# A change to a kernel

A Trainium2 kernel in Tile. Each change is traced through the code before it is run; then its result is given, and at the end why.

## The reference

~~~python
import numpy as np
import jax
import jax.numpy as jnp
def _softmax(x, axis=-1):
    return jax.nn.softmax(x, axis=axis)
def _gelu(x):
    return jax.nn.gelu(x, approximate=True)
def _silu(x):
    return jax.nn.silu(x)
def _sigmoid(x):
    return jax.nn.sigmoid(x)
def _layernorm(x, axis=-1, eps=1e-05):
    m = jnp.mean(x, axis=axis, keepdims=True)
    v = jnp.var(x, axis=axis, keepdims=True)
    return (x - m) / jnp.sqrt(v + eps)
def _scatter_add(tgt, idx, src, axis=0):
    return tgt.at[idx].add(src)
def _segment_sum(src, seg, n):
    return jax.ops.segment_sum(src, seg, n)
kernel_name = 'mk_pixart_seq_d1_seqx_r4_8f379d'
def setup_inputs(seed: int=0):
    np.random.seed(seed)
    _w = jnp.asarray
    def _rec_inputs():
        import jax
        import jax.numpy as jnp
        _rk = jax.random.key(seed)
        x = -0.0003929 + 0.9999 * jax.random.normal(jax.random.fold_in(_rk, 1), (8, 512, 256), jnp.float32)
        _lenS = 512 - jax.random.randint(jax.random.fold_in(_rk, 7), (8,), 0, max(1, 512 // 4) + 1, jnp.int32)
        _lenS2 = 64 - jax.random.randint(jax.random.fold_in(_rk, 8), (8,), 0, max(1, 64 // 4) + 1, jnp.int32)
        cond_1024 = 0.00782532 + 1.00527 * jax.random.normal(jax.random.fold_in(_rk, 11), (8, 256), jnp.float32)
        _ctx_1024P = jax.random.normal(jax.random.fold_in(_rk, 12), (8, 16, 256), jnp.float32)
        _ctx_1024c = jax.random.dirichlet(jax.random.fold_in(_rk, 512), 0.3 * jnp.ones((16,), jnp.float32), (8, 64))
        _ctx_1024t = jnp.einsum('bsk,bkd->bsd', _ctx_1024c, _ctx_1024P)
        _ctx_1024t = _ctx_1024t * jax.lax.rsqrt(jnp.mean(jnp.square(_ctx_1024t)) + 1e-12) * 0.953939
        ctx_1024 = -0.000761806 + 0.999296 * (_ctx_1024t + 0.3 * jax.random.normal(jax.random.fold_in(_rk, 612), (8, 64, 256), jnp.float32))
        return (x, cond_1024, ctx_1024)
    x, cond_1024, ctx_1024 = _rec_inputs()
    def _L0_xcond_setup():
        import jax, jax.numpy as jnp
        import numpy as np
        H = 256
        RH = 2 * H
        E = 3
        B, T, P = (8, 512, 64)
        LN_EPS = 1e-05
        def _layer_norm(x, gamma, beta):
            mu = jnp.mean(x, axis=-1, keepdims=True)
            var = jnp.mean(jnp.square(x - mu), axis=-1, keepdims=True)
            return (x - mu) * jax.lax.rsqrt(var + LN_EPS) * gamma + beta
        key = jax.random.key(seed)
        ks = jax.random.split(key, 24)
        s = lambda fan_in: 1.0 / np.sqrt(fan_in)
        inp = {'mix_hidden_states': jax.random.normal(ks[0], (B, T, H), jnp.float32), 'global_anchor': jax.random.normal(ks[1], (B, H), jnp.float32), 'prototype_bank': jax.random.normal(ks[2], (B, P, H), jnp.float32), 'ln_gamma': jnp.ones((H,), jnp.float32), 'ln_beta': jnp.zeros((H,), jnp.float32), 'Wq': jax.random.normal(ks[3], (H, H), jnp.float32) * s(H), 'Wk': jax.random.normal(ks[4], (H, H), jnp.float32) * s(H), 'Wv': jax.random.normal(ks[5], (H, H), jnp.float32) * s(H), 'router_W': jax.random.normal(ks[6], (3 * H, E), jnp.float32) * s(3 * H), 'router_b': jnp.zeros((E,), jnp.float32), 'e_w1': jax.random.normal(ks[7], (E, 3 * H, RH), jnp.float32) * s(3 * H), 'e_b1': jnp.zeros((E, RH), jnp.float32), 'e_w2': jax.random.normal(ks[8], (E, RH, H), jnp.float32) * s(RH), 'e_b2': jnp.zeros((E, H), jnp.float32), 'gate_w1': jax.random.normal(ks[9], (3 * H, H), jnp.float32) * s(3 * H), 'gate_b1': jnp.zeros((H,), jnp.float32), 'gate_w2': jax.random.normal(ks[10], (H, H), jnp.float32) * s(H), 'gate_b2': jnp.zeros((H,), jnp.float32), 'out_w': jax.random.normal(ks[11], (H, H), jnp.float32) * s(H), 'out_b': jnp.zeros((H,), jnp.float32)}
        return inp
    _L0_xcond_all = _L0_xcond_setup()
    _L0_xcond_in = {k: v for k, v in _L0_xcond_all.items() if k in ('ln_gamma', 'ln_beta', 'Wq', 'Wk', 'Wv', 'router_W', 'router_b', 'e_w1', 'e_b1', 'e_w2', 'e_b2', 'gate_w1', 'gate_b1', 'gate_w2', 'gate_b2', 'out_w', 'out_b')}
    del _L0_xcond_all
    return {'x': x, 'cond_1024': cond_1024, 'ctx_1024': ctx_1024, 'L0_xcond_ln_gamma': _L0_xcond_in['ln_gamma'], 'L0_xcond_ln_beta': _L0_xcond_in['ln_beta'], 'L0_xcond_Wq': _L0_xcond_in['Wq'], 'L0_xcond_Wk': _L0_xcond_in['Wk'], 'L0_xcond_Wv': _L0_xcond_in['Wv'], 'L0_xcond_router_W': _L0_xcond_in['router_W'], 'L0_xcond_router_b': _L0_xcond_in['router_b'], 'L0_xcond_e_w1': _L0_xcond_in['e_w1'], 'L0_xcond_e_b1': _L0_xcond_in['e_b1'], 'L0_xcond_e_w2': _L0_xcond_in['e_w2'], 'L0_xcond_e_b2': _L0_xcond_in['e_b2'], 'L0_xcond_gate_w1': _L0_xcond_in['gate_w1'], 'L0_xcond_gate_b1': _L0_xcond_in['gate_b1'], 'L0_xcond_gate_w2': _L0_xcond_in['gate_w2'], 'L0_xcond_gate_b2': _L0_xcond_in['gate_b2'], 'L0_xcond_out_w': _L0_xcond_in['out_w'], 'L0_xcond_out_b': _L0_xcond_in['out_b']}
def reference(x, cond_1024, ctx_1024, L0_xcond_ln_gamma, L0_xcond_ln_beta, L0_xcond_Wq, L0_xcond_Wk, L0_xcond_Wv, L0_xcond_router_W, L0_xcond_router_b, L0_xcond_e_w1, L0_xcond_e_b1, L0_xcond_e_w2, L0_xcond_e_b2, L0_xcond_gate_w1, L0_xcond_gate_b1, L0_xcond_gate_w2, L0_xcond_gate_b2, L0_xcond_out_w, L0_xcond_out_b):
    import jax
    import jax.numpy as jnp
    def _L0_xcond_ref(mix_hidden_states, global_anchor, prototype_bank, ln_gamma, ln_beta, Wq, Wk, Wv, router_W, router_b, e_w1, e_b1, e_w2, e_b2, gate_w1, gate_b1, gate_w2, gate_b2, out_w, out_b):
        import jax, jax.numpy as jnp
        import numpy as np
        H = 256
        RH = 2 * H
        E = 3
        B, T, P = (8, 512, 64)
        LN_EPS = 1e-05
        def _layer_norm(x, gamma, beta):
            mu = jnp.mean(x, axis=-1, keepdims=True)
            var = jnp.mean(jnp.square(x - mu), axis=-1, keepdims=True)
            return (x - mu) * jax.lax.rsqrt(var + LN_EPS) * gamma + beta
        x = mix_hidden_states
        nx = _layer_norm(x, ln_gamma, ln_beta)
        q = nx @ Wq
        k = prototype_bank @ Wk
        v = prototype_bank @ Wv
        scores = jnp.einsum('bth,bph->btp', q, k) * H ** (-0.5)
        weights = jax.nn.softmax(scores, axis=-1)
        evidence = jnp.einsum('btp,bph->bth', weights, v)
        anchor = jnp.broadcast_to(global_anchor[:, None, :], nx.shape)
        combined = jnp.concatenate([nx, evidence, anchor], axis=-1)
        router_logits = combined @ router_W + router_b
        router_probs = jax.nn.softmax(router_logits, axis=-1)
        h = jax.nn.silu(jnp.einsum('btc,ecr->bter', combined, e_w1) + e_b1)
        expert_out = jnp.einsum('bter,erh->bteh', h, e_w2) + e_b2
        routed = jnp.sum(expert_out * router_probs[..., None], axis=-2)
        g = jax.nn.sigmoid(jax.nn.silu(combined @ gate_w1 + gate_b1) @ gate_w2 + gate_b2)
        refined_delta = g * (routed @ out_w + out_b)
        return x + refined_delta
    x = _L0_xcond_ref(x, cond_1024, ctx_1024, L0_xcond_ln_gamma, L0_xcond_ln_beta, L0_xcond_Wq, L0_xcond_Wk, L0_xcond_Wv, L0_xcond_router_W, L0_xcond_router_b, L0_xcond_e_w1, L0_xcond_e_b1, L0_xcond_e_w2, L0_xcond_e_b2, L0_xcond_gate_w1, L0_xcond_gate_b1, L0_xcond_gate_w2, L0_xcond_gate_b2, L0_xcond_out_w, L0_xcond_out_b)
    return x
_drawn_inputs = setup_inputs
def setup_inputs(seed=0):
    import zlib
    import numpy as np
    out = dict(_drawn_inputs(seed))
    spreads = {'L0_xcond_ln_gamma': (1.0, 0.2),
     'L0_xcond_ln_beta': (0.0, 0.622),
     'L0_xcond_router_b': (0.0, 0.8),
     'L0_xcond_e_b1': (0.0, 0.41),
     'L0_xcond_e_b2': (0.0, 0.1),
     'L0_xcond_gate_b1': (0.0, 0.8),
     'L0_xcond_gate_b2': (0.0, 0.8),
     'L0_xcond_out_b': (0.0, 0.1)}
    factors = {}
    for name, (base, spread) in spreads.items():
        noise = np.random.default_rng([zlib.crc32(name.encode()), seed]).standard_normal(out[name].shape)
        drawn = base * np.exp(spread * noise) if base else spread * noise
        out[name] = jnp.asarray(drawn.astype(out[name].dtype))
    for name, factor in factors.items():
        out[name] = (out[name] * factor).astype(out[name].dtype)
    return out
~~~

## The kernel

This version passes the check below. Parts that the changes do not touch are left out, as marked.

~~~python
from contextlib import ExitStack
import concourse.bass as bass
import concourse.tile as tile
from concourse import mybir
from concourse.masks import make_identity
from concourse._compat import with_exitstack
F32 = mybir.dt.float32
AF = mybir.ActivationFunctionType
ALU = mybir.AluOpType
AX = mybir.AxisListType
PSUM = bass.MemoryType.PSUM
@with_exitstack
# ... lines 13 to 36 left out
):
    nc = tc.nc
    P = 128
    B, T, H = x.shape
    CT = context.shape[1]
    E, C3, RH = e_w1.shape
    KH = H // P
    NT = T // P
    RC = RH // P
# ... lines 46 to 49 left out
    ED = E - 1
    NP = B // 2
    LN_EPS = 1e-5
    SCALE = float(H) ** -0.5
    const = ctx.enter_context(tc.tile_pool(name="const", bufs=1))
    dram = ctx.enter_context(tc.tile_pool(name="dram", bufs=2, space=bass.MemoryType.DRAM))
    setup = ctx.enter_context(tc.tile_pool(name="setup", bufs=2))
    xpool = ctx.enter_context(tc.tile_pool(name="xpool", bufs=2))
    npool = ctx.enter_context(tc.tile_pool(name="npool", bufs=2))
    work = ctx.enter_context(tc.tile_pool(name="work", bufs=2))
    hpool = ctx.enter_context(tc.tile_pool(name="hpool", bufs=1))
# ... lines 61 to 63 left out
    def bank(i, name):
        ps = psum.tile([P, 512], F32, tag=f"b{i}", name=name)
        bank_of[ps.name] = i
        return ps
    def spares(*banks):
        spare[:] = banks
    def misc(name):
# ... lines 71 to 78 stand in the diff
    behind_t = const.tile([P, 1], F32, tag="behind_t", name="behind_t")
    def gpsimd_behind(column):
        nc.gpsimd.tensor_copy(behind_t, column)
# ... lines 82 to 84 left out
    TB = 32
    NH = T // 2
    NJ = NH // TB
    SIDES = [(i, h) for i in range(2) for h in range(2)]
# ... lines 89 to 92 left out
        lo = h * NH + a * P
# ... lines 94 to 102 left out
    def load_x_blocks(b):
        S["xb", b] = xpool.tile([P, KH, T], F32, tag="xb", name=f"xb_{b}")
        load_blocks([S["xb", b][:, k, :] for k in range(KH)], x[b], 5 if b == B - 2 else 0)
    def rows_of(w):
# ... lines 107 to 126 stand in the diff
    rw, rw2, m0, rw_all, gamma_all = (
        scr[:, NL : NL + 3 * KH * E].rearrange("p (k e) -> p k e", e=E),
        scr[:, NL + P : NL + P + KH * TB].rearrange("p (k e) -> p k e", e=TB),
        scr[:, NL + 2 * P : NL + 2 * P + KH * B],
# ... lines 131 to 141 left out
    for src, n in (
        (e_b1.rearrange("e (c p) -> (e c) p", p=P), NE),
        (gate_b1.rearrange("(c p) -> c p", p=P), KH),
        (ln_gamma.rearrange("(c p) -> c p", p=P), KH),
        (ln_beta.rearrange("(c p) -> c p", p=P), KH),
        (gate_b2.rearrange("(c p) -> c p", p=P), KH),
# ... lines 148 to 168 left out
    S1, S2, S4 = range(3)
    def load_first(g, part):
        src, n = (e_w1[g], RH) if g < E else (gate_w1, H)
        lo = part * KH
# ... lines 173 to 178 left out
        src = e_w1[g] if g < E else gate_w1
        nc.sync.dma_start(wa[g], rows_of(src[anchor, :]))
    def combine(a, sums, add):
        (a11, a12), (a21, a22) = a
        s1, s2, s4 = sums
# ... lines 184 to 209 left out
    QB = 32
# ... lines 211 to 229 left out
        for _ in range(n):
# ... lines 231 to 272 left out
        ps = bank(1, "ps_kq").rearrange("p (m n) -> p m n", n=H)
# ... lines 274 to 282 left out
        ps = bank(1 - m, f"ps_m_{m}")
# ... lines 284 to 290 left out
        first = m0[:, m * B : (m + 1) * B]
# ... lines 292 to 299 left out
        ps = bank(1, "ps_rb")
# ... lines 301 to 309 left out
        dst = rrow.rearrange("e (i j) -> e j i", i=2)
        src = ps[:ED, :B].rearrange("e (j i) -> e j i", i=2)
        nc.scalar.activation(dst, src, AF.Identity, bias=rb_c[:, 0:1])
# ... lines 313 to 323 left out
    def spread_router_bias():
        for i in range(2):
            nc.gpsimd.dma_start(
                rbias[row_half(i), :, :].rearrange("p j e -> p (j e)"),
                rbd[i].rearrange("j e -> (j e)").partition_broadcast(CT),
            )
# ... lines 330 to 343 stand in the diff
    abias = const.tile([P, NCH, B], F32, tag="abias", name="abias")
    ar = {}
    def turned(ps, rows_of_k, weights, first):
        for k in range(KH):
            w = weights[:, k, :].rearrange("p (c i f) -> p i c f", i=P // QB, f=QB)
            for i in range(P // QB):
                dst = ps[i * QB : (i + 1) * QB, first : first + weights.shape[2] // (P // QB)]
# ... lines 351 to 355 left out
        ps = bank(3, "ps_ar_e")[:, : KH * QB]
# ... lines 357 to 360 left out
        ps = bank(7, "ps_ar")
# ... lines 362 to 364 left out
        blocks = work.tile([P, KH, T], F32, tag="xg", name="ar_blocks", bufs=1)[:, 0, :]
# ... lines 366 to 370 left out
    def anchor_columns(g):
        n = RC if g < E else KH
        cs = slice(g * RC, g * RC + n)
        nc.vector.tensor_tensor(
            abias[:, cs, :],
            ar[g].rearrange("p (c b) -> p c b", b=QB)[:, :, :B],
            b1_c[:, cs].unsqueeze(2).to_broadcast([P, n, B]),
            ALU.add,
# ... lines 379 to 384 stand in the diff
    ow_sb = const.tile([P, KH, H], F32, tag="ow_sb", name="ow_sb")
    gw2_sb = const.tile([P, KH, H], F32, tag="gw2_sb", name="gw2_sb")
    gw2s = const.tile([P, 3, P], F32, tag="gw2s", name="gw2s")
    w2 = {}
    def load_blocks(dst, src, halved=0):
        for k, plane in enumerate(dst):
            for i in range(P // TB):
                lo = k * P + i * TB
                n = NH if k * (P // TB) + i < halved else T
                for t in range(0, T, n):
                    nc.sync.dma_start(
                        plane[i * TB : (i + 1) * TB, t : t + n].rearrange("r (j c) -> r j c", c=TB),
# ... lines 397 to 412 stand in the diff
        if u == 0:
            w2["T"] = [
                work.tile([P, T], F32, tag="r22", name="w2T_0", bufs=1),
                work.tile([P, 2, NJ, TB], F32, tag="w", name="w2T_1", bufs=1).rearrange(
# ... lines 417 to 423 left out
    def second_layer(u):
        e, i = u // 2, 2 * (u % 2)
        ps = bank((4, 6, 7, 3)[u % 4], f"ps_w2o_{u}")
        for d in range(2):
            for k in range(KH):
                c = k * H + d * P
                nc.tensor.matmul(
                    ps[:, d * H : (d + 1) * H], w2["T"][u % 2][:, c : c + P], ow_sb[:, k, :],
                    start=(k == 0), stop=(k == KH - 1),
                )
        c = e * RC + i
# ... lines 435 to 440 stand in the diff
            [[a[:, :, k, i, :] for k in range(2)] for i in range(2)],
            [w2s[:, s, e * RC // 2 : (e + 1) * RC // 2, :] for s in (S1, S2, S4)],
# ... lines 443 to 451 left out
    S = {}
# ... lines 453 to 502 left out
        sums = lg[:, 2, a * NT : (a + 1) * NT]
# ... lines 504 to 524 left out
        xg = work.tile([P, KH, T], F32, tag="xg", name=f"xg_{b}", bufs=1)
# ... lines 526 to 528 left out
        xg = S.pop(("xg", b))
# ... lines 530 to 534 left out
    def combine_x(j, engine, ts=range(4)):
        b11, b21, b12, b22 = (S["nxT", 2 * j + i][:, k, :] for i in range(2) for k in range(KH))
        if 0 in ts:
            S["T", j] = work.tile([P, 3, T], F32, tag="T", name=f"T_{j}", bufs=1)
        t1, t2, t4 = (S["T", j][:, i, :] for i in range(3))
        t3 = b12
        for i, (dst, p, q) in enumerate(((t1, b12, b11), (t2, b22, t1), (t3, b22, b12), (t4, b21, t2))):
# ... lines 542 to 544 left out
        ps = misc(f"ps_s_{j}")
# ... lines 546 to 557 left out
        ps = S.pop(("ps_s", j))
# ... lines 559 to 636 left out
    def spread_probabilities(j):
        n = E * NJ
        prT = work.tile([P, TB], F32, tag="prT", name=f"prT_{j}", bufs=1)
        nc.vector.transpose(prT, pr)
        pd = dram.tile([len(SIDES), E * NH], F32, tag="pd", name=f"pd_{j}")
        for q, (i, h) in enumerate(SIDES):
# ... lines 643 to 654 stand in the diff
        if ("vw", j) not in S and j > JS:
            S["vw", j] = w1[:, KH, :]
        elif ("vw", j) not in S:
            S["vw", j] = work.tile([P, R0 + ED], F32, tag="vw", name=f"vw_{j}", bufs=1)
        n0, n1 = (g * RH, (g + 1) * RH) if g < E else (G0, R0 + ED)
        vw = S["vw", j][:, n0:n1]
        ps = misc(f"ps_vw_{j}_{g}")[:, : n1 - n0]
# ... lines 662 to 676 left out
    JS = NP - 2
# ... lines 678 to 711 left out
        ((b11, b12), (b21, b22)), ts = block_columns(part)
        t1, t2, t4 = (t.rearrange("p k b c -> p k (b c)") if len(t.shape) > 3 else t for t in ts)
        dst, p, m = ((t1, b12, b11), (t2, b22, t1), (b12, b22, b12), (t4, b21, t2))[n]
# ... lines 715 to 717 left out
    def late_product(part, n, ps, start=False):
        ((b11, b12), (b21, b22)), ts = block_columns(part)
        t1, t2, t4 = (t.rearrange("p k b c -> p k (b c)") if len(t.shape) > 3 else t for t in ts)
# ... lines 721 to 724 left out
        first, second = S["vw", JS], w1[:, KH, :]
# ... lines 726 to 755 left out
    U, Z, Y = {}, {}, {}
    last_half, finished = {}, {}
    def product(ps, lhsT, rhs, start=False):
        return nc.tensor.matmul(ps, lhsT, rhs, start=start, stop=True, skip_group_check=not start)
# ... lines 760 to 783 left out
    def silu(j, n, i, d, src=None):
        c = 2 * GROUPS[n] + d
        h = chunk(n, i, d)
        nc.scalar.activation(
            h, h if src is None else src, AF.Silu, bias=abias[:, c, 2 * j + i : 2 * j + i + 1]
        )
    def add(n, i, d, part):
        h = chunk(n, i, d)
# ... lines 792 to 797 stand in the diff
        return nx_operands(j, n, which)[1:]
    def nx_operands(j, n, which):
# ... lines 800 to 802 left out
        def a(k, d):
            return w1[:, k, (c + d) * P : (c + d + 1) * P]
        dst, lhsT, rhs = {
            1: (U, a(0, 0), A[:, 0, :]),
            2: (Y, a(1, 0), A[:, 1, :]),
            3: (Z, ws[:, S4, q, :], Bx[:, 1, :]),
            4: (U, a(1, 1), T_[:, 2, :]),
            5: (Z, ws[:, S1, q, :], T_[:, 0, :]),
# ... lines 811 to 816 left out
    def weigh_chunk(j, m, i, d):
        q = GROUPS[m]
        if d is None:
            b12 = hidden(j, q, 0, 1)
# ... lines 821 to 827 stand in the diff
            for step in steps.get(point, ()):
                step()
        for i in range(2):
            for k in range(KH):
                S["hg", i, k] = hpool.tile([P, T], F32, tag=f"hg{i}{k}", name=f"hg_{2 * j + i}_{k}")
# ... lines 833 to 849 left out
    SLOTS = (
# ... lines 851 to 905 left out
        "P3.6 P4.6 | df.5 s01.5 w00.6",
        "P3.4 P4.4 | s01.6 a10.6",
    )
# ... lines 909 to 915 stand in the diff
        "U.2": 1, "Y.3": 3, "Y.1": 2, "U.3": 0, "Z.3": 4, "U.4": 5, "Y.4": 2, "U.6": 3,
        "Z.6": 6, "U.5": 1, "Z.5": 4, "Z.4": 7, "Y.5": 2, "Y.6": 0,
    }
    ORDER_3 = (
# ... lines 920 to 945 left out
        "P4.6t/0 P4.4b/1 df.6 P4.6t/1 P4.3b/0 U.6/0 w11.6 P4.3b/1 U.6/1 V.4/0 df.3 P4.5t/1 "
        "s01.3 V.4/1 P4.4t/0 w11.4 P4.6b/0 s01.5 P4.4t/1 P4.6b/1 w01.3 "
    )
    LATE_3 = (
# ... lines 950 to 955 stand in the diff
        "I2.2": 1, "I3.1": 3, "Z.5": 0, "Y.1": 2, "U.5": 5, "Y.2": 6, "Z.4": 0, "X.1": 2,
# ... lines 957 to 959 left out
    SLOTS_0 = (
# ... lines 961 to 999 left out
        "U.3 P2.4 | w10.2",
        "P3.4 P5.6 | w11.2 a00.4",
        "P7.6 Z.6 | a10.4 s00.4",
        "P7.4 P2.6 | w01.2 s10.4 w11.3",
# ... lines 1004 to 1010 stand in the diff
        "P4.4 P3.6 | a11.5 s01.3 w11.6",
        "U.6 V.6 | s00.5 w01.3",
        "P4.6 V.5 | s11.5 lg0.3 w00.5",
        "U.5 P3.5 | w11.5",
        "P4.5 P4.6 | lg1.0 lg1.1",
        "P3.5 P4.4 | s01.6 lg1.2 lg1.3",
# ... lines 1017 to 1030 stand in the diff
        "Y.6": 4, "Z.6": 5, "Y.5": 6, "Z.5": 0,
    }
    def half_layers(j):
        slots, late, home = (SLOTS, LATE, HOME) if j else (SLOTS_0, LATE_0, HOME_0)
# ... lines 1035 to 1061 left out
        b0 = 2 * j + 2
# ... lines 1063 to 1092 left out
        def step(token):
# ... lines 1094 to 1127 left out
            elif kind == "s01":
                silu(j, n, 0, 1, U[n])
                read_bank(U[n])
# ... lines 1131 to 1139 stand in the diff
                half(token, k)
            for token in steps.split():
                step(token)
# ... lines 1143 to 1148 left out
    TOP, BOTTOM = row_half(0), row_half(1)
    LOW, HIGH = slice(0, NH), slice(NH, T)
    def inner_tiles():
        first, second = (xpool.tile([P, NT, H], F32, tag="x", name=f"inner_{i}") for i in range(2))
        first, second = (t.rearrange("p t h -> p (t h)") for t in (first, second))
# ... lines 1154 to 1168 left out
        add = nc.vector.tensor_tensor
        for p, step in steps:
# ... lines 1171 to 1195 left out
        x2, x3 = (S["nxT", 2 * j + i][:, 1, :] if ("nxT", 2 * j + i) in S else None for i in range(2))
        c1, c2, c3 = S["in"]
        sub = lambda dst, p, q: nc.vector.tensor_tensor(dst, p, q, ALU.subtract)
        todo = {
            "x1": lambda: nc.scalar.copy(c2[TOP, LOW], x2[BOTTOM, HIGH]),
            "x2": lambda: nc.scalar.copy(c1[BOTTOM, LOW], c1[TOP, HIGH]),
            "x3": lambda: nc.scalar.copy(c1[BOTTOM, HIGH], c2[TOP, HIGH]),
            "x4": lambda: nc.scalar.copy(c3[TOP], x3[BOTTOM, HIGH]),
            "d1": lambda: sub(c1[TOP, LOW], x2[TOP, HIGH], x2[TOP, LOW]),
# ... lines 1205 to 1212 left out
        for step in steps:
# ... lines 1214 to 1218 left out
        def a(v):
            q = 2 * m + v
            return w1[:, 1, 2 * q * P : (2 * q + 1) * P] if p == 2 else ws[:, S4, q, :]
# ... lines 1222 to 1231 left out
    def last_half_layers(j):
# ... lines 1233 to 1245 left out
        banks = {"U.0": U[0], "Z.0": Z[0], "Y.0": Y[0]}
# ... lines 1247 to 1250 left out
        def read(key):
            read_bank(banks[key])
            return banks[key]
# ... lines 1254 to 1288 left out
        def quarters(p, m):
            return S["h", p - 2, m].rearrange("p r (a t) -> p (r a) t", t=NH)
        def step(token):
# ... lines 1292 to 1327 left out
            elif kind[0] == "a":
                role = {"a00": "Y", "a11": "U", "a10": "Z"}[kind]
                add(n, int(kind[1]), int(kind[2]), read(f"{role}.{n}"))
            else:
# ... lines 1332 to 1340 stand in the diff
    gate_sums = {}
    def gate_differences(j, steps=range(4)):
        (b11, b12), (b21, b22) = [[S["hg", i, k] for i in range(2)] for k in range(2)]
        if 0 in steps:
            gate_sums[j] = [
                work.tile([P, T], F32, tag=tag, name=f"g_{name}_{j}", bufs=n)
                for name, tag, n in (("t2", "r21", 1), ("t3", "yb", 2), ("t4", "yb", 2))
            ]
        t2, t3, t4 = gate_sums[j]
        todo = ((b12, b12, b11), (t2, b22, b12), (t3, t2, b11), (t4, b21, t2))
        for n in steps:
            dst, p, m = todo[n]
# ... lines 1353 to 1358 stand in the diff
        hg = [[S["hg", i, k] for i in range(2)] for k in range(2)]
        (b11, b12), (b21, b22) = hg
        gw = [[gw2_sb[:, k, i * P : (i + 1) * P] for k in range(2)] for i in range(2)]
        def scratch_x(tag):
            return work.tile([P, T], F32, tag=tag, name=f"g_{tag}_{j}", bufs=1)
        def gate(k, i, src, part=None):
            if part is not None:
                nc.vector.tensor_tensor(hg[k][i], src, part, ALU.add)
                src = hg[k][i]
            nc.scalar.activation(hg[k][i], src, AF.Sigmoid, bias=gb2_c[:, k : k + 1])
        t2, t3, t4 = gate_sums.pop(j)
        g1, g2, g22 = scratch_x("r11"), scratch_x("r12"), scratch_x("r22")
# ... lines 1371 to 1377 stand in the diff
        run("first")
        spares(6, 7, 4)
        product(y, gw[0][1], b21, start=True)
        product(u, gw2s[:, S2, :], t2)
# ... lines 1382 to 1388 left out
        run("values")
        product(u, gw[1][0], t3)
        gate(1, 1, g22, u)
        run("begin")
# ... lines 1393 to 1399 stand in the diff
            for q in range(NQ):
# ... lines 1401 to 1406 stand in the diff
                d, p, m = (
                    S["h", ii, e].rearrange("p (q k) t -> p q k t", k=2)[:, :, kk, :]
                    for kk, ii in ((k, i), (k2, i2), (k3, i3))
                )
                nc.vector.tensor_tensor(d, p, m, ALU.subtract)
# ... lines 1412 to 1423 stand in the diff
            nc.vector.tensor_tensor(r, r, ps, ALU.add)
        def store(yb, i, row, ts, queues):
            rows_out = out[2 * j + row, ts, :].rearrange("(j r) c -> r j c", r=TB)
            for m in range(P // TB):
                lo = i * P + m * TB
                queues[m % len(queues)].dma_start(
                    rows_out[:, :, lo : lo + TB],
# ... lines 1431 to 1442 stand in the diff
            nc.vector.transpose(yb, xb)
            nc.vector.tensor_tensor(r, r, S["hg", row, i], ALU.mult)
            nc.vector.tensor_tensor(r, r, yb, ALU.add)
        def gated(ps, i, row, ts):
            g = S["hg", row, i][:, ts]
            nc.vector.tensor_tensor(g, ps, g, ALU.mult)
            return g
        def finish_late(r, ps, i, row):
            g = gated(ps, i, row, slice(0, T))
# ... lines 1452 to 1457 stand in the diff
        ug = u
        u, y, z = (bank(i, f"ps_{n}2_{j}") for i, n in ((1, "u"), (3, "y"), (5, "z")))
        experts(u, lambda q: a(q, 0, 0), 0, 0, start=True)
        product(ug, gw[1][1], t4)
        gate(1, 0, ug)
        keep(r11, u)
# ... lines 1464 to 1490 stand in the diff
            rest = work.tile([P, 2, NT, P], F32, tag="xg", name="rest", bufs=1)
            for n, part in enumerate((S["hg", 0, 0], r)):
                pt = misc(f"pt_rest_{n}")
                for t in range(NT):
                    ts = slice(t * P, (t + 1) * P)
# ... lines 1496 to 1512 left out
        rest = turn_rest(r11)
# ... lines 1514 to 1518 left out
        y = work.tile([P, NT, P], F32, tag="yb", name="y_rows")
        for t in range(NT):
            finish_rows(y[:, t, :], rest, tokens[t], t, nc.sync if t % 2 else nc.scalar)
    with tc.manual_schedule(engines=None):
# ... lines 1523 to 1528 left out
        for dst, src in late_rows:
# ... lines 1530 to 1606 left out
        late = []
        for j in range(NP):
            within, between = {}, {}
            def put(where, n, step, *args):
                where.setdefault(n, []).append(lambda: step(*args))
# ... lines 1612 to 1631 left out
            elif j == JS:
                first, second, third, fourth = late_values(1, (6, 5, 7))
                put(within, 1, first)
                put(within, 5, second)
                put(within, 6, lambda third=third: third()())
                put(within, 7, fourth)
# ... lines 1638 to 1645 stand in the diff
                    put(between, "third", inner_weights, ((3, 3), (3, 4)))
                    put(between, "P1", inner_x, j + 1, ("x1",))
                put(between, "begin", transpose_blocks, b0)
# ... lines 1649 to 1673 stand in the diff
                    put(between, "P5", lambda: late[0]())
                put(between, "P7", softmax, j + 1)
                if j + 1 < JS:
# ... lines 1677 to 1686 stand in the diff
_INS = ["x", "cond_1024", "ctx_1024"] + [
    "L0_xcond_" + n
# ... lines 1689 to 1714 left out
~~~

## The check

Each version is built for the chip and then run in the instruction-level simulator with its race detector on. The run must end, and the outputs must be finite and agree with the reference within bounds. A version can fail by a data race, a semaphore race, a deadlock, NaN or inf, wrong values, a read of memory that it has not written, or a refusal by the build. The simulator fills memory that was never written with NaN and refuses most reads of bytes that still belong to an earlier tile. Tile gives a tile its slot at its first write; tiles of one tag take their slots in the order in which the code first writes them, while other ready work may be reordered; a deadlock over slots is found when the kernel is built.

## Change 1, to the kernel above

~~~diff
--- before.py
+++ after.py
@@ -71,8 +71,8 @@
         spare.append(spare.pop(0))
         return bank(spare[-1], name)
     spares(4, 6, 7, 5)
-    def h_tile(i, g, name):
-        return hpool.tile([P, RC, T], F32, tag=f"h{i}{g}", name=name)
+    def h_tile(i, name):
+        return hpool.tile([P, E, RC, T], F32, tag=f"h{i}", name=name)
     ident = const.tile([P, P], F32, tag="ident", name="ident")
     eps_t = const.tile([P, 1], F32, tag="eps_t", name="eps_t")
     warm_t = const.tile([P, 1], F32, tag="warm_t", name="warm_t")
@@ -107,20 +107,21 @@
         return w.rearrange("(k p) n -> p k n", p=P)
     NX = B * CT // P
     HK = KH * RH
-    def scratch(i, g, name):
-        return h_tile(i, g, name).rearrange("p r t -> p (r t)")
+    scr_tiles = [h_tile(i, f"scr_{i}") for i in range(2)]
+    def scratch(i, g):
+        return scr_tiles[i][:, g].rearrange("p r t -> p (r t)")
     def by_k(flat, n):
         return flat.rearrange("p (k n) -> p k n", n=n)
-    scr = scratch(1, 2, "scr_ctx")
+    scr = scratch(1, 2)
     ctx_sb, ctxT = by_k(scr[:, :HK], H), by_k(scr[:, HK:], B * CT)
-    scr = scratch(1, 1, "scr_w")
+    scr = scratch(1, 1)
     wk_sb, wq_sb, wqT, wv_sb = (by_k(scr[:, i * KH * H : (i + 1) * KH * H], H) for i in range(4))
-    scr = scratch(0, 2, "scr_k")
+    scr = scratch(0, 2)
     wkT, wkqT = (by_k(scr[:, i * KH * H : (i + 1) * KH * H], H) for i in range(2))
     rrow = scr[:ED, HK : HK + B]
-    scr = scratch(0, 0, "scr_wa0")
+    scr = scratch(0, 0)
     wa = {0: by_k(scr[:, :HK], RH), E: by_k(scr[:, HK : HK + KH * H], H)}
-    scr = scratch(1, 0, "scr_small")
+    scr = scratch(1, 0)
     rows = scr[:, P : 2 * P]
     zeros = nc.const_aps.tensor(0.0, [P, P])
     NL = 2 * P + H
@@ -330,14 +331,14 @@
     def store_router_rows(j):
         S["vrd", j] = dram.tile([2, ED, CT], F32, tag="vrd", name=f"vrd_{j}")
         for i in range(2):
-            nc.gpsimd.dma_start(
+            (nc.sync if j else nc.gpsimd).dma_start(
                 S["vrd", j][i].rearrange("e c -> c e"), S["vw", j][row_half(i), R0:]
             )
     def spread_router_rows(j):
         vrd = S.pop(("vrd", j))
         S["vr", j] = work.tile([P, ED, 2, TB], F32, tag="vr", name=f"vr_{j}", bufs=1)
         for i in range(2):
-            nc.gpsimd.dma_start(
+            (nc.sync if j else nc.gpsimd).dma_start(
                 S["vr", j][row_half(i), :, :, :].rearrange("p e g c -> p (e g c)"),
                 vrd[i].rearrange("e c -> (e c)").partition_broadcast(CT),
             )
@@ -379,6 +380,8 @@
         )
     w2o = const.tile([P, NE, H], F32, tag="w2o", name="w2o")
     w2s = const.tile([P, 3, NE // 2, P], F32, tag="w2s", name="w2s")
+    HC = P // 2
+    wsub = const.tile([P, 2, 3, E, HC], F32, tag="wsub", name="wsub")
     b2o = const.tile([P, KH, E], F32, tag="b2o", name="b2o")
     b2T = const.tile([P, KH, QB], F32, tag="b2T", name="b2T")
     nc.gpsimd.memset(b2T, 0.0)
@@ -397,16 +400,15 @@
                         src[t : t + n, lo : lo + TB].rearrange("(j r) c -> r j c", r=TB),
                     )
     def late_scratch():
-        scr = scratch(1, 1, "scr_wa")
+        scr = scratch(1, 1)
         wa[1], wa[2] = by_k(scr[:, :HK], RH), by_k(scr[:, HK:], RH)
     def load_second(e):
         if e + 1 < E:
             block = xpool.tile([P, KH, RH], F32, tag="xb", name=f"w2_{e}")
             w2[e] = [block[:, k, :] for k in range(KH)]
         else:
-            w2[e] = [
-                work.tile([P, RH], F32, tag=tag, name=f"w2_{e}_{tag}", bufs=1) for tag in ("r11", "r12")
-            ]
+            block = wsub.rearrange("p a s e c -> p (a s e c)")
+            w2[e] = [block[:, k * RH : (k + 1) * RH] for k in range(KH)]
         load_blocks(w2[e], e_w2[e])
     def transpose_second(u):
         e, i = u // 2, 2 * (u % 2)
@@ -435,6 +437,68 @@
         nc.scalar.copy(w2o[:, c : c + 2, :].rearrange("p c n -> p (c n)"), ps)
         if i:
             combine_second(e)
+        if u == 2 * E - 1:
+            for p in SPLIT:
+                combine_sub(p)
+    SPLIT = (2, 4)
+    def combine_sub(p):
+        (a11, a12), (a21, a22) = sub_weights(p)
+        s1, s2, s4 = sub_sums(p)
+        add = nc.gpsimd.tensor_tensor
+        add(s1, a21, a22, ALU.add)
+        add(s2, s1, a11, ALU.subtract)
+        add(a21, a21, a11, ALU.subtract)
+        add(s4, s2, a12, ALU.subtract)
+        for a in (s2, a11):
+            nc.gpsimd.tensor_scalar_mul(a, a, -1.0)
+    def restore_sub(p):
+        (a11, _), (a21, _) = sub_weights(p)
+        nc.gpsimd.tensor_scalar_mul(a11, a11, -1.0)
+        nc.gpsimd.tensor_tensor(a21, a21, a11, ALU.add)
+    def sub_weights(p):
+        lo = P if p == 4 else 0
+        w = w2o[:, 1::2, lo : lo + P].rearrange("p (e v) c -> p v e c", v=2)
+        return [[w[:, v, :, i * HC : (i + 1) * HC] for v in range(2)] for i in sub_rows(p)]
+    def sub_rows(p):
+        return (1, 0) if p == 4 else (0, 1)
+    def sub_sums(p):
+        return [wsub[:, SPLIT.index(p), s] for s in (S1, S2, S4)]
+    def sub_blocks(j, p):
+        i, k = (1, 0) if p == 4 else (0, 1)
+        return [
+            [S["h", i][:, :, 2 * v + k, t * NH : (t + 1) * NH] for t in range(2)] for v in range(2)
+        ]
+    def sub_temps(j):
+        def pieces(flat):
+            return [by_e(flat[:, n * E * NH : (n + 1) * E * NH]) for n in range(2)]
+        if j == JS:
+            tail = pieces(S["vw", j])
+        else:
+            tail = [
+                by_e(xpool.tile([P, NT, H], F32, tag="x", name=f"sub_{j}_{n}").rearrange("p t h -> p (t h)")[:, : E * NH])
+                for n in range(2)
+            ]
+        held = work.tile([P, 2 * ED * T], F32, tag="pb", name=f"sub_{j}", bufs=1)
+        S["sub", j] = {2: pieces(held), 4: tail}
+    def by_e(flat):
+        return flat.rearrange("p (e t) -> p e t", t=NH)
+    def sub_step(j, p, n):
+        (b11, b12), (b21, b22) = sub_blocks(j, p)
+        t1, t2 = S["sub", j][p]
+        dst, src = {0: (t1, b12), 1: (t1, b11), 5: (t2, b22), 2: (t2, t1), 3: (b12, b22), 4: (b21, t2)}[n]
+        if n in (0, 5):
+            nc.sync.dma_start(dst, src)
+        else:
+            nc.gpsimd.dma_start(dst, src, accum_op=ALU.add)
+    def sub_operands(j, p, n):
+        (a11, a12), (a21, a22) = sub_weights(p)
+        s1, s2, s4 = sub_sums(p)
+        (b11, b12), (b21, b22) = sub_blocks(j, p)
+        t1, t2 = S["sub", j][p]
+        return {
+            1: (a11, b11), 2: (a12, b21), 3: (s4, b22), 4: (a22, b21),
+            5: (s1, t1), 6: (s2, t2), 7: (a21, b12),
+        }[n]
     def combine_second(e):
         a = w2o[:, e * RC : (e + 1) * RC, :].rearrange("p (q k) (i c) -> p q k i c", k=2, i=2)
         combine(
@@ -643,12 +707,19 @@
             nc.gpsimd.dma_start(
                 pd[q].rearrange("(n c) -> n c", c=TB), prT[q * TB : q * TB + n, :]
             )
-        S["pb", j] = work.tile([P, 2, 2, E, NH], F32, tag="pb", name=f"pb_{j}", bufs=1)
+        first = [work.tile([P, T], F32, tag=f"r1{i + 1}", name=f"pb0_{j}_{i}", bufs=1) for i in range(2)]
+        rest = work.tile([P, 2, 2, ED, NH], F32, tag="pb", name=f"pb_{j}", bufs=1)
+        for i in range(2):
+            nc.gpsimd.dma_start(by_side(first[i]), pd[2 * i : 2 * i + 2, :NH].partition_broadcast(P))
         for i in range(2):
             nc.gpsimd.dma_start(
-                S["pb", j][:, i].rearrange("p h e t -> p h (e t)"),
-                pd[2 * i : 2 * i + 2].partition_broadcast(P),
-            )
+                rest[:, i].rearrange("p h e t -> p h (e t)"),
+                pd[2 * i : 2 * i + 2, NH:].partition_broadcast(P),
+            )
+        S["pb", j] = first, rest
+    def probabilities(j, i, e):
+        first, rest = S["pb", j]
+        return rest[:, i, :, e - 1, :] if e else by_side(first[i])
     def by_side(flat):
         return flat.rearrange("p (h t) -> p h t", h=2)
     def value_weights(j, g, copy=nc.scalar.copy, whole=True):
@@ -792,6 +863,11 @@
         nc.vector.tensor_tensor(h, h, part, ALU.add)
     def keep_part(n, i, d, part):
         nc.scalar.copy(chunk(n, i, d), part)
+    def hidden_tiles(j):
+        for i in range(2):
+            S["h", i] = h_tile(i, f"h_{2 * j + i}")
+            for e in range(E):
+                S["h", i, e] = S["h", i][:, e]
     def hidden(j, q, k, i):
         return S["h", i, 2 * q // RC][:, (2 * q + k) % RC, :]
     def nx_factors(j, n, which):
@@ -821,7 +897,15 @@
             nc.vector.tensor_tensor(b12, b12, hidden(j, q, 0, 0), ALU.subtract)
         else:
             h = by_side(hidden(j, q, d, i))
-            nc.vector.tensor_tensor(h, h, S["pb", j][:, i, :, 2 * q // RC, :], ALU.mult)
+            p = probabilities(j, i, 2 * q // RC)
+            if j == NP - 1 or not d or i:
+                nc.vector.tensor_tensor(h, h, p, ALU.mult)
+                return
+            for t in range(2):
+                if t == q % 2:
+                    nc.vector.scalar_tensor_tensor(h[:, t, :], h[:, t, :], -1.0, p[:, t, :], ALU.mult, ALU.mult)
+                else:
+                    nc.vector.tensor_tensor(h[:, t, :], h[:, t, :], p[:, t, :], ALU.mult)
     def gate_layer(j, steps):
         n = 0
         def run(point):
@@ -909,7 +993,8 @@
     LATE = (
         "s01.4 a10.4",
         "s10.6 s10.4",
-        "w01.5 w01.6 w01.4 w10.6 w10.4 df.6 df.4",
+        "w01.5 w01.6 w01.4 df.6 df.4",
+        "w10.6 w10.4",
     )
     HOME = {
         "U.0": 0, "Z.0": 2, "Y.0": 3, "W.0": 1, "Y.2": 4, "Z.2": 5, "U.1": 6, "Z.1": 7,
@@ -950,6 +1035,7 @@
         "",
         "s10.4 s01.4 s01.6",
         "w01.5 w10.4 w01.4 w01.6 df.4",
+        "",
     )
     HOME_3 = {
         "Z.1": 7, "U.1": 4, "Z.3": 5, "I2.0": 6, "I3.0": 1, "U.2": 7, "W.0": 3, "Z.2": 6,
@@ -1004,7 +1090,7 @@
         "P7.5 P7.6 | a00.6",
         "P2.5 P7.4 | w10.3 t0 s00.6",
         "Y.5 Z.5 | w00.4 a11.4",
-        "P5.6 P5.5 | w10.4 s11.4",
+        "P5.6 P5.5 | s11.4",
         "P4.3 P7.5 | w00.6 k11.6 w11.4",
         "P5.5 P2.5 | a11.6 t1",
         "U.4 P4.3 | k11.5 a00.5 s11.6",
@@ -1017,14 +1103,14 @@
         "P3.6 P4.5 | s01.4 a10.5",
     )
     UNITS_0 = (
-        "s10.5 w01.6 a10.6 s01.5 s10.6",
-        "w01.4",
-        "t2 w10.5",
+        "s10.5 w01.6 a10.6 s01.5",
+        "t2 s10.6 w01.4",
+        "",
         "t3 xb0 xb1 w01.5",
         "t4",
-        "t5 w10.6",
+        "t5",
     )
-    LATE_0 = ("", "", "df.1 df.2 df.3 df.4 df.5 df.6")
+    LATE_0 = ("df.1 df.2 df.3 df.4 df.5 df.6", "", "", "w10.4 w10.5 w10.6")
     HOME_0 = {
         "U.0": 0, "Z.0": 2, "Y.0": 3, "W.0": 1, "U.2": 4, "Z.1": 5, "U.1": 6, "Y.1": 7, "Z.2": 1,
         "Y.2": 2, "U.6": 3, "U.3": 7, "Y.3": 0, "U.5": 2, "Z.3": 5, "U.4": 1, "Z.4": 0, "Y.4": 6,
@@ -1131,9 +1217,7 @@
             else:
                 silu(j, n, i, d)
         opened = set()
-        for e in range(E):
-            for i in range(2):
-                S["h", i, e] = h_tile(i, e, f"h_{2 * j + i}_{e}")
+        hidden_tiles(j)
         for slot in slots:
             products, steps = slot.split("|")
             for k, token in enumerate(products.split()):
@@ -1332,9 +1416,7 @@
                 i, d = int(kind[1]), int(kind[2])
                 src = {"s01": "U"}.get(kind) if not n else {"s00": "Y", "s10": "X", "s01": "U"}.get(kind)
                 silu(j, n, i, d, None if src is None else read(f"{src}.{n}"))
-        for e in range(E):
-            for i in range(2):
-                S["h", i, e] = h_tile(i, e, f"h_{2 * j + i}_{e}")
+        hidden_tiles(j)
         for token in ORDER_3.split():
             step(token)
         S["late", j] = [lambda t=tokens: [step(x) for x in t.split()] for tokens in LATE_3]
@@ -1353,6 +1435,9 @@
             nc.vector.tensor_tensor(dst, p, m, ALU.subtract)
     def outputs(j, steps):
         last = j == NP - 1
+        if last:
+            for p in SPLIT:
+                restore_sub(p)
         def run(point):
             for step in steps.get(point, ()):
                 step()
@@ -1371,7 +1456,7 @@
         u, z, y = (bank(i, f"ps_g{n}_{j}") for n, i in (("u", 0), ("z", 2), ("y", 4)))
         product(u, gw[0][0], b11, start=True)
         product(z, gw2s[:, S1, :], b12, start=True)
-        finish, finish_silu, weigh_last = S.pop(("late", j))
+        finish, finish_silu, weigh_last, weigh_more = S.pop(("late", j))
         finish()
         nc.scalar.copy(g1, u)
         nc.scalar.copy(g22, z)
@@ -1393,7 +1478,6 @@
         weigh_last()
         run("gate")
         NQ = NE // 2
-        pb = S["pb", j]
         def a(q, i, k):
             return w2o[:, 2 * q + k, i * P : (i + 1) * P]
         def experts(ps, lhs, k, i, start=False):
@@ -1401,6 +1485,16 @@
                 product(ps, lhs(q), hidden(j, q, k, i), start=start and q == 0)
         def combo(s):
             return lambda q: w2s[:, s, q, :]
+        def fourth_differences():
+            def quarters(k, i, e, at):
+                return S["h", i, e].rearrange("p c (h t) -> p (c h) t", h=2)[:, at, :]
+            for e in range(E):
+                for lo, step, op in ((1, 3, ALU.subtract), (0, 5, ALU.add)):
+                    d, b21 = (
+                        quarters(k, i, e, slice(lo + 2 * k, lo + 2 * k + step + 1, step))
+                        for k, i in ((0, 1), (1, 0))
+                    )
+                    nc.vector.tensor_tensor(d, b21, d, op)
         def subtract(dst, other):
             (k, i), (k2, i2), (k3, i3) = dst, *other
             for e in range(E):
@@ -1412,12 +1506,12 @@
         def bias_sum(role, i, row):
             r = work.tile([P, T], F32, tag=role, name=f"{role}_{j}", bufs=1)
             nc.scalar.activation(
-                by_side(r), pb[:, row, :, 1, :], AF.Identity, bias=b2o[:, i, 0:1],
+                by_side(r), probabilities(j, row, 1), AF.Identity, bias=b2o[:, i, 0:1],
                 scale=b2o[:, i, 1:2],
             )
             for e in range(2, E):
                 nc.vector.scalar_tensor_tensor(
-                    by_side(r), pb[:, row, :, e, :], b2o[:, i, e : e + 1], by_side(r), ALU.mult, ALU.add
+                    by_side(r), probabilities(j, row, e), b2o[:, i, e : e + 1], by_side(r), ALU.mult, ALU.add
                 )
             return r
         def keep(r, ps):
@@ -1431,12 +1525,20 @@
                     yb[m * TB : (m + 1) * TB, ts].rearrange("r (j c) -> r j c", c=TB),
                 )
         def finish(r, ps, i, row):
+            nc.vector.tensor_tensor(r, r, ps, ALU.add)
+            finish_sum(r, i, row)()
+        def weigh_sum(r, i, row):
+            nc.vector.tensor_tensor(r, r, S["hg", row, i], ALU.mult)
+        def finish_sum(r, i, row):
+            weigh_sum(r, i, row)
+            return turn_sum(r, i, row)
+        def turn_sum(r, i, row):
             yb = work.tile([P, T], F32, tag="yb", name=f"yb_{2 * j + row}_{i}")
-            nc.vector.tensor_tensor(r, r, ps, ALU.add)
-            nc.vector.tensor_tensor(r, r, S["hg", row, i], ALU.mult)
             nc.vector.transpose(yb, r)
-            nc.gpsimd.tensor_tensor(yb, yb, S["xb", 2 * j + row][:, i, :], ALU.add)
-            store(yb, i, row, slice(0, T), (nc.sync,))
+            def send():
+                nc.gpsimd.dma_start(yb, S["xb", 2 * j + row][:, i, :], accum_op=ALU.add)
+                store(yb, i, row, slice(0, T), (nc.sync,))
+            return send
         def finish_early(r, i, row):
             xb = S["xb", 2 * j + row][:, i, :]
             yb = work.tile([P, T], F32, tag="yb", name=f"yb_{2 * j + row}_{i}")
@@ -1452,6 +1554,52 @@
             nc.vector.tensor_tensor(r, r, g, ALU.add)
             nc.vector.transpose(g, r)
             store(g, i, row, slice(0, T), (nc.scalar, nc.sync))
+        def split_products(sums, send):
+            chain, fifth, banks = (
+                {p: bank(b, f"ps_{name}{p}_{j}") for p, b in zip(SPLIT, bs)}
+                for name, bs in (("chain", (0, 2)), ("fifth", (6, 7)), ("split", (5, 4)))
+            )
+            tile_ = work.tile([P, KH, T], F32, tag="xg", name=f"sub_g_{j}", bufs=1)
+            rest = {p: tile_[:, n, :] for n, p in enumerate(SPLIT)}
+            near, far = ({p: (TOP, BOTTOM)[sub_rows(p)[n]] for p in SPLIT} for n in range(2))
+            def home(p, n):
+                if n in (1, 6, 7):
+                    return chain[p][far[p], LOW]
+                if n == 5:
+                    return fifth[p][near[p], LOW]
+                return banks[p][far[p] if n == 4 else near[p], HIGH if n == 3 else LOW]
+            def both(n):
+                todo = [(home(p, n), *sub_operands(j, p, n)) for p in SPLIT]
+                for e in range(E):
+                    for ps, lhs, rhs in todo:
+                        product(ps, lhs[:, e, :], rhs[:, e, :], start=n in (1, 2, 4, 5) and e == 0)
+            def read(n, dst, rows, ts):
+                for p in SPLIT:
+                    src, to = home(p, n), dst[p][rows[p], ts]
+                    if ts == slice(0, T):
+                        src, to = src.unsqueeze(1).to_broadcast([HC, 2, NH]), by_side(to)
+                    nc.scalar.copy(to, src)
+            both(1)
+            read(1, rest, near, LOW)
+            both(2)
+            for p in (4, 2):
+                sub_step(j, p, 4)
+            send()
+            run("split")
+            both(6)
+            read(6, banks, near, HIGH)
+            both(5)
+            read(5, banks, far, HIGH)
+            read(5, rest, near, HIGH)
+            both(7)
+            read(7, rest, far, slice(0, T))
+            both(3)
+            for p in SPLIT:
+                nc.vector.tensor_tensor(sums[p], sums[p], rest[p], ALU.add)
+            run("last")
+            both(4)
+            for p in SPLIT:
+                keep(sums[p], banks[p])
         r11, r22, r12, r21 = (
             bias_sum(f"r{i + 1}{row + 1}", i, row) for i, row in ((0, 0), (1, 1), (0, 1), (1, 0))
         )
@@ -1464,27 +1612,46 @@
         run("P1")
         experts(z, combo(S1), 0, 1, start=True)
         subtract((0, 1), ((1, 1), (0, 1)))
+        weigh_more()
+        if not last:
+            sub_temps(j)
+            for n in (0, 5, 1, 2):
+                sub_step(j, 2, n)
         keep(r22, z)
         run("P8")
         subtract((0, 0), ((0, 1), (0, 0)))
         run("P5")
         experts(u, combo(S2), 0, 1)
         keep(r12, u)
-        gpsimd_behind(r12[:, 0:1])
+        if not last:
+            fourth_differences()
+            if j == JS:
+                (b11, b12), _ = sub_blocks(j, 4)
+                nc.vector.tensor_tensor(S["sub", j][4][0], b12, b11, ALU.add)
+            for n in (5,) if j == JS else (0, 5, 1):
+                sub_step(j, 4, n)
+            run("t1")
+            sub_step(j, 4, 2)
+            for p in SPLIT:
+                sub_step(j, p, 3)
+            run("t2")
+        else:
+            gpsimd_behind(r12[:, 0:1])
         run("P6")
-        if j + 1 < NP:
-            experts(y, lambda q: a(q, 0, 1), 1, 0, start=True)
-            finish(r11, y, 0, 0)
-            run("P2")
-            subtract((0, 1), ((1, 0), (0, 1)))
-            experts(u, lambda q: a(q, 1, 0), 0, 0)
-            finish(r22, u, 1, 1)
-            run("P7")
+        if not last:
             experts(z, combo(S4), 1, 1)
             finish(r12, z, 0, 1)
             run("P3")
-            experts(u, lambda q: a(q, 1, 1), 0, 1)
-            finish(r21, u, 1, 0)
+            experts(u, lambda q: a(q, 1, 0), 0, 0)
+            keep(r21, u)
+            keep(r22, u)
+            send = finish_sum(r22, 1, 1)
+            run("P7")
+            split_products({2: r11, 4: r21}, send)
+            finish_sum(r11, 0, 0)()
+            weigh_sum(r21, 1, 0)
+            run("turn")
+            turn_sum(r21, 1, 0)()
             run("P4")
             return
         def turn_rest(r):
@@ -1638,8 +1805,8 @@
             if j + 1 < NP:
                 b0, b1 = 2 * j + 2, 2 * j + 3
                 if j + 2 < NP:
-                    put(between, "begin", load_x, b0 + 2)
-                    put(between, "begin", load_x, b1 + 2)
+                    put(between, "split", load_x, b0 + 2)
+                    put(between, "last", load_x, b1 + 2)
                 else:
                     put(between, "first", inner_weights, ((3, 1), (2, 1), (2, 2), (2, 4)))
                     put(between, "second", inner_weights, ((3, 2), (2, 3)))
@@ -1649,25 +1816,31 @@
                 put(between, "gate", regroup_x, b1)
                 put(between, "values", value_weights, j + 1, E)
                 put(between, "begin", store_router_rows, j + 1)
-                put(between, "begin", spread_router_rows, j + 1)
+                put(between, "P1", spread_router_rows, j + 1)
                 put(between, "P8", transpose_blocks, b1)
                 if j == JS:
                     put(between, "P8", inner_x, j + 1, ("x4",))
-                    put(between, "P5", inner_x, j + 1, ("d1", "d2", "d3", "d4", "x2", "x3"))
+                    put(between, "P3", inner_x, j + 1, ("d1", "d2", "d3", "d4", "x2", "x3"))
                 if j + 1 == JS:
                     put(between, "P6", lambda: late[1]())
                 put(between, "P6", scores, j + 1)
                 if j + 1 == JS:
                     put(between, "P6", lambda: late.append(late[2]()))
+                if j + 1 < JS:
+                    put(between, "P6", value_weights, j + 1, 2, nc.scalar.copy, False)
+                    put(between, "P3", value_differences, j + 1, 2)
                 put(between, "P6", exponents, j + 1)
                 if j + 1 == JS:
                     put(between, "P6", lambda: late.pop()())
+                    put(between, "P3", lambda: late[3]())
                     for n in range(4):
-                        put(between, "P6", late_difference, 1, n)
-                put(between, "P6", combine_x, j + 1, nc.gpsimd)
-                if j + 1 < JS:
-                    put(between, "P6", value_weights, j + 1, 2)
-                elif j + 1 == JS:
+                        put(between, "P3", late_difference, 1, n)
+                for point, ts in (
+                    (("t2", (0, 1)), ("split", (2, 3))) if j == JS
+                    else (("t1", (0,)), ("t2", (1,)), ("P3", (2,)), ("split", (3,)))
+                ):
+                    put(between, point, combine_x, j + 1, nc.gpsimd, ts)
+                if j + 1 == JS:
                     def late_start():
                         late[:] = late_values(0, (0, 2, 4))
                     put(between, "P1", late_start)
@@ -1677,10 +1850,8 @@
                     put(between, "P7", value_weights, j + 1, 0)
                 put(between, "P7", evidence_logits, j + 1)
                 put(between, "P7", router_logits, j + 1)
-                if j + 1 == JS:
-                    put(between, "P7", lambda: late[3]())
-                put(between, "P3", turn_weights, j + 1)
-                put(between, "P3", router_exp, j + 1)
+                put(between, "turn", turn_weights, j + 1)
+                put(between, "turn", router_exp, j + 1)
             gate_layer(j, within)
             (half_layers if j + 1 < NP else last_half_layers)(j)
             outputs(j, between)
~~~

### Trace

1. Hunks in order.
 - `h_tile` is now one `[P, E, RC, T]` tile per `i` (tags `h0`, `h1`). `scratch` takes slices of two `scr_tiles`.
 - Router-row DMAs for j>0 move to `nc.sync`.
 - New const `wsub` `[P, 2, 3, E, 64]`; it also holds the third `w2` block, formerly in `r11`/`r12`.
 - New `combine_sub`, `restore_sub`, `sub_blocks`, `sub_temps`, `sub_step`, `sub_operands`: a Winograd level inside products 2 and 4.
 - `pb` shrinks to `ED` experts; expert 0 goes to `r11`/`r12`.
 - `weigh_chunk` negates some halves.
 - `LATE`, `LATE_0`, `UNITS_0` and `SLOTS_0` move `w10` work; `outputs` takes four late steps.
 - `finish` is divided; its residual add becomes an accumulating DMA.
 - New `split_products` on banks 0, 2, 6, 7, 5, 4. The main sequence and the `put` points move.

2. Space. `wsub` adds 2·3·3·64·4 = 4608 bytes. `pb` falls from 2·2·3·256·4 = 12288 to 8192 bytes, so these two give +512 bytes. The `h` tags hold 24 KiB each, as three 8 KiB tiles did. `sub_{j}` in tag `pb` is 2·2·512 floats, 8192 bytes, which fits. The `x` slots have 1024 floats and 768 are used. The full total cannot be formed from the printed lines.

3. Does `wsub` hold the `w2` block? It has 1152 floats and `block[:, k * RH : (k + 1) * RH]` reaches 1024. `combine_sub` overwrites it only at `u == 2 * E - 1`, after the last transpose in program order, and it is the same tile, so Tile orders the two. Closed.

4. Do the weight changes disturb other readers? `sub_weights` takes `w2o[:, 1::2, lo : lo + P]`: odd chunks (k=1), columns 0–127 for p=2 and 128–255 for p=4. The non-last path reads `a(q, 0, 0)` and `a(q, 1, 0)`, both even chunks. The last path calls `restore_sub`: a11 is negated back, then a21 + a11 undoes a21 − a11. It closes.

5. Signs for p=2. With i=0, k=1, `t == q % 2` negates b11 (v=0, t=0) and b22 (v=1, t=1). Steps 0 and 5 copy t1 = b12 and t2 = −b22. Step 1 gives t1 = b12−b11. Step 2 gives t2 = −(b22−b12+b11). Step 3 gives b12−b22. Step 4 gives b21−(b22−b12+b11). On the weights, s2 and a11 are negated, s4 = a21+a22−a11−a12, and a21 becomes a21−a11. Products 1, 3, 6 and 7 each pair two negated factors, so their signs are right; 5 is direct. Product 4 is a22·(b21−T2), the sign needed to add it to U7. `both(2)` reads b21 before `sub_step(j, p, 4)` changes it. The scheme is sound algebraically:
 C11 = P1+P2, C12 = P1+P6+P5+P3, C21 = P1+P6+P7+P4, C22 = P1+P6+P7+P5.

6. Accumulating DMAs are issued by `nc.gpsimd.dma_start(..., accum_op=ALU.add)`. The Trainium skill ties accumulation to the GpSimd queue, so the engine is legal. It also warns that an accumulate must wait for earlier access to its bytes; the operands are Tile tiles, whose dependencies carry completion waits. Closed.

7. Shapes in `split_products`. lhs `[128, 64]`, rhs `[128, 256]`, output 64 partitions × 256 fp32. For p=2 near is `TOP`, far is `BOTTOM`; p=4 is the reverse. `chain` uses banks 0 and 2, `fifth` 6 and 7, `banks` 5 (p=2) and 4 (p=4). Each tile is one full bank: columns 0–255 are `LOW`, 256–511 `HIGH`.

8. Could an earlier tile still hold one of those banks? z in bank 5 is read by `finish(r12, z, 0, 1)` before the new tile's first write. Whether `router_logits` leaves a bank to be read by `router_exp`, now at "turn", depends on left-out lines; nothing is concluded.

9. Start flags: `start=n in (1, 2, 4, 5) and e == 0`. The chain bank opens with P1 at far `LOW`; P6 and P7 land there without start and add, giving P1, then P1+P6, then P1+P6+P7. Fifth opens on its own bank. Both close.

10. Split bank for p=2, bank 5, in code order:
 - `both(2)` writes near `LOW` = partitions 0–63, columns 0–255, first with start. By the Trainium skill's PSUM page a starting matmul clears the written bits over the whole 2 KiB bank on each quadrant it writes. Bits for partitions 0–63, columns 0–511 become clear, and only columns 0–255 are set again.
 - `read(6, banks, near, HIGH)` runs `nc.scalar.copy(to, src)`, putting P1+P6 in partitions 0–63, columns 256–511. The same page says ScalarE writes neither set nor clear the bits, so they remain clear.
 - `read(5, banks, far, HIGH)` puts P5 in partitions 64–127, columns 256–511.
 - `both(3)` writes near `HIGH` with start False for e = 0, 1, 2.

11. Does P3 at e=0 add to the copied P1+P6? The bits are clear there, so a matmul without start overwrites. After e=0 the region holds only the first expert's P3; e=1 and e=2 add. The seed P1+P6 is lost. Could another matmul have set those bits in between? `both(6)` and `both(7)` write chain banks 0 and 2, `both(5)` banks 6 and 7, and work at `run("split")` cannot own bank 5 or 4 while these tiles live. None sets them.

12. Is P1+P6 added again to near `HIGH`? `rest` near `LOW` gets P1, near `HIGH` gets P5 by `read(5, rest, near, HIGH)`, and the far rows get P1+P6+P7. `sums += rest` then `keep(sums[p], banks[p])` gives near `HIGH` = P5+P3. C12 needs P1+P6 as well, so it is missing. For p=4 the same happens in bank 4 with rows exchanged.

13. The far half by comparison: `both(4)` starts on far `LOW`, which clears bits but not data, and no matmul follows onto far `HIGH`, so the copied P5 survives. C21 and C22 are complete. The loss is confined to C12 of each split product.

14. Reach. `split_products` runs for every j except the last, and its sums go through `finish_sum`/`turn_sum` to the output. The lost term is a full product sum over experts for a 64 × 256 block of each split sum, not a rounding term. All data are finite and written, so neither NaN nor a read refusal comes from it.

15. Weighing. The lost seed is certain on every schedule, since Tile orders bank accesses as written. The possible bank-holding deadlock and the changed lifetime of the merged `h` tiles rest on unprinted lines and rank below it. The forecast is finite wrong values, from `both(3)` overwriting the ScalarE seed in the split banks.

Verdict before the run: it gives wrong values (chance of passing: 24 in 100).

### Result

The version gave wrong values.

~~~text
output 0 (8, 512, 256): relative error 1.822e-01 (under 2e-2 is asked for); farthest at (2, 341, 254): -0.9974480867385864 for 1.748871088027954
~~~

## Trying a fix

Steps 10 to 12 found this fault. The message's farthest point, (2, 341, 254), fits it: batch 2 is row 0 of j = 1, and channel 254 with token 341 falls in the near `HIGH` quarter of `r21`, product 4's C12; 1.822e-01 is the overall relative error.

~~~diff
--- before.py
+++ after.py
@@ -1566,7 +1566,7 @@
                 if n in (1, 6, 7):
                     return chain[p][far[p], LOW]
-                if n == 5:
+                if n in (3, 5):
                     return fifth[p][near[p], LOW]
-                return banks[p][far[p] if n == 4 else near[p], HIGH if n == 3 else LOW]
+                return banks[p][far[p] if n == 4 else near[p], LOW]
             def both(n):
                 todo = [(home(p, n), *sub_operands(j, p, n)) for p in SPLIT]
@@ -1591,8 +1591,8 @@
             both(5)
             read(5, banks, far, HIGH)
-            read(5, rest, near, HIGH)
             both(7)
             read(7, rest, far, slice(0, T))
             both(3)
+            read(3, rest, near, HIGH)
             for p in SPLIT:
                 nc.vector.tensor_tensor(sums[p], sums[p], rest[p], ALU.add)
~~~

P3 now adds onto P5 in `fifth`, whose written bits P5's own matmuls set; P1+P6 stays in the split bank, where no matmul follows on near `HIGH`. `rest` carries P5+P3, so C12 has all four terms. Banks 6 and 7 are held until `both(3)` is read, before `run("last")`; no printed line asks for them in between. A second numerical fault behind this one is the main risk. Chance of passing: 85 in 100.

The patched version gave wrong values.

~~~text
output 0 (8, 512, 256): relative error 1.422e-01 (under 2e-2 is asked for); farthest at (5, 494, 131): -3.6429622173309326 for -1.878391981124878
~~~

### A second try, on top of the first

The relative error fell from 1.822e-01 to 1.422e-01, and the farthest point moved to (5, 494, 131): batch 5, row 1, channel half 1, which is `r22`, no split product. The lost seed is likely gone, and a fault it hid shows. `silu(j, n, 0, 1, U[n])` makes a token's digits i then d, so `w10` likely weighs `hidden(j, q, 0, 1)`, the b12 that `df` overwrites with b12 − b11. The change runs `df.6 df.4` in `weigh_last` and `w10.6 w10.4` in `weigh_more`; `LATE_0` does the same with groups 4 to 6. So b12 enters unweighted and the weighed b11 is weighed twice. A repair must weigh b12 first; only b21 (`w01`) can wait for `weigh_more`. `LATE_3` keeps the right order.

~~~diff
--- before.py
+++ after.py
@@ -994,6 +994,6 @@
         "s01.4 a10.4",
         "s10.6 s10.4",
-        "w01.5 w01.6 w01.4 df.6 df.4",
-        "w10.6 w10.4",
+        "w10.6 w10.4 df.6 df.4",
+        "w01.5 w01.6 w01.4",
     )
     HOME = {
@@ -1111,5 +1111,5 @@
         "t5",
     )
-    LATE_0 = ("df.1 df.2 df.3 df.4 df.5 df.6", "", "", "w10.4 w10.5 w10.6")
+    LATE_0 = ("", "", "w10.4 w10.5 w10.6 df.1 df.2 df.3 df.4 df.5 df.6", "")
     HOME_0 = {
         "U.0": 0, "Z.0": 2, "Y.0": 3, "W.0": 1, "U.2": 4, "Z.1": 5, "U.1": 6, "Y.1": 7, "Z.2": 1,
~~~

Each b12 is now weighed before its difference, ahead of the first product on it. For j = 1 and 2 b21 of groups 4 to 6 is weighed in `weigh_more`, before `sub_step` copies it and before `sub_temps` takes the `pb` slot; no printed line between the two steps reads b21. No tile, bank or byte is added. The remaining risk is a third fault in unprinted lines, or a token that left-out code parses in another order. Chance of passing: 84 in 100.

The patched version passed the check.

The run confirms both cures together; the order repair was not run without the seed repair, and the patched version was not run on a chip. "`LATE_0` does the same" is loose: its `df` ran in `finish`, not `weigh_last`. The parser of the `w` tokens was guessed at. Given up: the late place of `w10`, the early place of `df` in `LATE_0`, and banks 6 and 7 until product 3 is read.

## Why change 1 failed

Two rules decide the case. The PSUM rule is the Trainium skill's: a starting matmul clears the written bits of the whole bank in the quadrants it writes, a ScalarE write sets none, and a matmul without start overwrites where the bit is clear. A later product adds to a seed only where the bit is set. A matmul that writes the seed sets it, as P5 in `fifth` now does for P3.

The second is the code's: `df` subtracts `hidden(j, q, 0, 0)` from `hidden(j, q, 0, 1)` in place, so both chunks must be weighed first. `experts(z, combo(S1), 0, 1, start=True)` and `subtract((0, 1), ((1, 1), (0, 1)))` also precede `weigh_more()`. Before the change, `LATE` had "w10.6 w10.4" ahead of "df.6 df.4", and no split bank was seeded by a copy. Only `w01`, first needed by `sub_step`, can wait.

A chip would compute the same wrong sums.

The trace in hindsight. The forecast was right, and its cause is one of two. Steps 10 to 12 decided it. Recounted: 4608 bytes for `wsub`, 12288 to 8192 for `pb`, net +512; the signs of step 5 hold.

The omission is that step 1 lists the moved `w10` work and no later step tests it against `df`, whose subtraction is printed in `weigh_chunk`. The first try repaired the seed alone, and its run still gave wrong values.

Steps 8 and 15 left bank holding and the merged `h` tiles open because of unprinted lines. The failing version was itself built and ran to its comparison, so no bank or slot deadlocked. The patched version keeps the tiles in banks 6 and 7 until product 3 is read, leaves the merged `h` tiles alone, and passes.

To carry over. When a PSUM partial sum is seeded by a ScalarE or VectorE write, follow the written bits from the last starting matmul in that bank and quadrant. When in-place scheduling tokens are moved, check each against every step that reads or writes its chunk, here `w10` against `df`, `experts` and `subtract`.
